# A change to a kernel

A Trainium2 kernel in raw Bass. Each change is traced through the code before it is run; then its result is given, and at the end why.

## The inputs

The reference program's inputs, by name, type and shape:

~~~text
x: float32 [3125, 64]
src: int32 [100000]
dst: int32 [100000]
edge_attr_64: float32 [100000, 64]
edge_type_8: int32 [100000]
edge_weight: float32 [100000]
L0_gnn_W0: float32 [64, 64]
L0_gnn_b0: float32 [64]
L0_gnn_a0: float32 [1, 128]
L0_gnn_ab0: float32 [1]
L0_gnn_W1: float32 [64, 64]
L0_gnn_b1: float32 [64]
L0_gnn_a1: float32 [1, 128]
L0_gnn_ab1: float32 [1]
L0_gnn_W2: float32 [64, 64]
L0_gnn_b2: float32 [64]
L0_gnn_a2: float32 [1, 128]
L0_gnn_ab2: float32 [1]
L1_gnn_u: float32 [16, 64]
L1_gnn_W1a: float32 [128, 128]
L1_gnn_b1a: float32 [128]
L1_gnn_W1b: float32 [128, 64]
L1_gnn_b1b: float32 [64]
L1_gnn_W2a: float32 [192, 128]
L1_gnn_b2a: float32 [128]
L1_gnn_W2b: float32 [128, 64]
L1_gnn_b2b: float32 [64]
L2_gnn_weight: float32 [8, 64, 64]
L2_gnn_self_loop_w: float32 [64, 64]
L3_gnn_W1p: float32 [128, 64]
L3_gnn_b1p: float32 [128]
L3_gnn_W1n: float32 [128, 64]
L3_gnn_b1n: float32 [128]
L3_gnn_W2p: float32 [64, 128]
L3_gnn_b2p: float32 [64]
L3_gnn_W2n: float32 [64, 128]
L3_gnn_b2n: float32 [64]
~~~

## The kernel

This version passes the check below. Parts that the changes do not touch are left out, as marked.

~~~python
import concourse.bass as bass
from concourse import mybir
from contextlib import ExitStack, contextmanager
FP32 = mybir.dt.float32
FP16 = mybir.dt.float16
BF16 = mybir.dt.bfloat16
UINT8 = mybir.dt.uint8
INT32 = mybir.dt.int32
INT16 = mybir.dt.int16
ALU = mybir.AluOpType
ACT = mybir.ActivationFunctionType
AX = mybir.AxisListType
P = 128
N = 3125
# ... lines 15 to 18 left out
TN = 125
NT = N // TN
NPAD = NT * P
ET = 784
# ... lines 23 to 25 left out
BATCH = 4
PRE_JOBS = 8
ET_LOADED = NT * PRE_JOBS * BATCH
# ... lines 29 to 32 left out
NTRIPLE = BINS // SLOTS
NCHUNK = NTRIPLE * NT
NTILE = NCHUNK * SLOTS
LEFT = NTILE * P
FIRST_FETCH = 5
NSLOT = LEFT + EPAD + 2 * P
FIELD = H + 3
REC = H + 7
# ... lines 41 to 46 stand in the diff
MOVED_SEARCH = (10, 8, 8)
SHIFT_BLOCKS, BLOCK_GROUPS = 5, 5
MOVED_DENSE = (range(24), range(23), range(23))
WIN = 25
NWIN = N // WIN
GROUP_WIN = 5
GROUP = GROUP_WIN * WIN
NGROUP = N // GROUP
# ... lines 55 to 100 left out
def semaphores(nc, tag):
    held = []
    def sem(name):
        held.append(nc.alloc_semaphore(f"{tag}_{name}"))
        return held[-1]
    yield sem
    nc.clear_and_free_semaphores(held)
    nc.all_engine_barrier()
class Chain:
    def __init__(self, eng, sem):
        self.eng, self.sem, self.n = eng, sem, 0
# ... lines 112 to 132 left out
class Program:
    def __init__(self, nc, ctx, dram):
        self.nc, self.ctx, self.dram = nc, ctx, dram
        sb = self.sb
        self.x = sb("x", [P, NT, D])
        self.h = sb("h", [P, NT, D])
        self.acc = sb("acc", [P, NT, FIELD])
        self.ident = sb("ident", [P, P])
        self.ident16 = sb("ident16", [P, P], FP16)
        self.lane = sb("lane", [P, RELS])
        self.minus_lane = sb("minus_lane", [P, 1])
        self.bin_lane = sb("bin_lane", [P, BIN_ROWS])
        self.bin_first = sb("bin_first", [P, BINS])
        self.all_rows = sb("all_rows", [P, NT, P], INT16)
        self.tile_first = sb("tile_first", [P, NT, SLOTS])
        self.left_tiles = sb("left_tiles", [1, 1], INT32)
        self.idx = sb("idx", [P, ET_LOADED], INT32)
        self.zero_idx = sb("zero_idx", [P, 2], INT32)
        self.zero_rec = sb("zero_rec", [P, REC])
        self.dinv = sb("dinv", [P, NT, 2])
        self.d_low = sb("d_low", [P, NT])
        self.per_node = sb("per_node", [P, 4, NT])
        self.var = sb("var", [P, NT, 2])
        self.std = sb("std", [P, NT, 2])
        self.ones = sb("ones", [P, P])
        self.z = sb("z", [P, NT, ZROW])
        self.table = sb("table", [P, NT, H])
        self.node_midT = sb("node_midT", [P, NB * P])
        self.node_out = sb("node_out", [P, NB, D])
        self.big = sb("big", [P, NT, H])
        self.weight = {}
        for name, rows, cols in WEIGHTS:
            self.weight[name] = sb("w_" + name, [rows, cols])
        self.psum = ctx.enter_context(nc.psum_tensor("psum", [P, 8, 512], FP32))
        dram_rows = lambda name, rows, cols: nc.dram_tensor(name, (rows, cols), FP32, kind="Internal").ap()
        self.slots = dram_rows("slots", NSLOT, REC)
        self.recs = nc.dram_tensor("recs", (P, NT * STAGED * BATCH, REC), FP32, kind="Internal").ap()
        self.edge_rows = dram_rows("edge_rows", NPAD, H)
        self.x_rows = dram_rows("x_rows", NPAD, D)
        self.piece_rows = nc.dram_tensor("piece_rows", (NPAD, 3 * D), BF16, kind="Internal").ap()
        self.near_rows = dram_rows("near_rows", NPAD, D + 2)
        self.far_rows = dram_rows("far_rows", NPAD, H)
        self.term_rows = dram_rows("term_rows", NPAD, H)
        self.hot_rows = nc.dram_tensor("hot_rows", (NCHUNK, P, SLOTS * P), BF16, kind="Internal").ap()
    def place_slots(self):
        sb = self.sb
        self.slot_lo = sb("slot_lo", [P, NTILE], FP16)
        self.slot_key = sb("slot_key", [P, NTILE])
        self.slot_row = sb("slot_row", [P, NCHUNK], INT32)
        self.slot_dst = sb("slot_dst", [P, NTILE])
        self.slot_w = sb("slot_w", [P, NTILE, 2])
    def sb(self, name, shape, dtype=FP32):
        return self.ctx.enter_context(self.nc.sbuf_tensor(name, shape, dtype))
# ... lines 186 to 192 left out
def score_weights(k, chain, out, product, layer):
    v = k.nc.vector
    chain.link(v.memset(out[:, :], 0.0))
    v.tensor_copy(out[0:D, 0:D], k.weight[f"W0{layer}"][:, :])
    v.memset(out[D:D + 1, D:D + 1], 1.0)
    chain.link(v.tensor_copy(out[D:D + 1, 0:D], k.weight[f"b_0{layer}"][D:D + 1, :]))
    for j, name in enumerate(("a_src", "a_dst")):
        chain.link(v.tensor_tensor(product[:, :], out[:, 0:D], k.weight[f"{name}{layer}"][0:D + 1, :], ALU.mult))
        chain.link(v.tensor_reduce(out[:, D + 1 + j:D + 2 + j], product[:, :], AX.X, ALU.add))
def edge_slots(k, att, meta, keys):
    nc, d = k.nc, k.dram
    with ExitStack() as ctx, semaphores(nc, "es") as sem:
        sb = lambda name, shape, dt=FP32: ctx.enter_context(nc.sbuf_tensor("es_" + name, shape, dt))
# ... lines 206 to 208 left out
        marked, squared = sem("marked"), sem("squared")
# ... lines 210 to 232 left out
        mask, count = sb("mask", [P, 2, ET]), sb("count", [P, 2, ET])
# ... lines 234 to 237 left out
        total, before = sb("total", [P, 1]), sb("before", [P, 2])
# ... lines 239 to 247 left out
        with nc.Block() as block:
            @block.sync
            def _(sp):
# ... lines 251 to 263 left out
                for c in range(0, NCHUNK, FILL):
                    to = k.slots[c * SLOTS * P:(c + FILL) * SLOTS * P, :]
                    sp.dma_start(to.rearrange("(p s) f -> p (s f)", p=P), flat[:, 0:per]).then_inc(k.filled, 16)
            @block.scalar
            def _(act):
                act.wait_ge(ends_ready, 1)
                act.dma_start(att.ends[0, :].rearrange("(p t) -> p t", t=7), low[:, :]).then_inc(ends_out, 16)
                act.dma_start(att.ends[1, :].rearrange("(p t) -> p t", t=7), high[:, :]).then_inc(ends_out, 16)
                act.wait_ge(ends_out, 32)
                act.dma_start(all_low[:, :], att.ends[0, :].partition_broadcast(P)).then_inc(ends_in, 16)
                act.dma_start(all_high[:, :], att.ends[1, :].partition_broadcast(P)).then_inc(ends_in, 16)
                act.wait_ge(loaded, 4 * 16)
                nc.scalar.activation(meta[:, 0:ET, 1], w[:, :], ACT.Relu).then_inc(marked, 1)
                nc.scalar.activation(meta[:, 0:ET, 2], w[:, :], ACT.Relu, scale=-1.0).then_inc(marked, 1)
# ... lines 278 to 302 left out
            def _(pool):
# ... lines 304 to 318 left out
                nc.gpsimd.memset(meta[:, ET:, :], 0.0)
# ... lines 320 to 324 left out
                for j in range(2):
                    nc.gpsimd.dma_start(att.ranges[j, :].rearrange("(p o) -> p o", o=1), ends[0:NWIN, 2 + j:3 + j])\
                        .then_inc(ranges_out, 16)
                pool.wait_ge(ranges_out, 32)
                nc.gpsimd.dma_start(ranges[:, 0:2, :], att.ranges.rearrange("(o a) b -> o a b", o=1)).then_inc(ranges_in, 16)
            @block.vector
            def _(dve):
                v, chain = nc.vector, Chain(dve, step)
                v.memset(k.big[:, :, :], 0.0).then_inc(cleared, 1)
# ... lines 334 to 352 left out
                v.tensor_copy(keys.ramp[:, :], ramp_i[:, :])
                v.tensor_copy(keys.base[:, :], base_i[:, :])
                chain.link(v.tensor_copy(first_t[:, 0:1], first_t_i[:, :]))
                v.tensor_scalar(first_t[:, 1:2], first_t[:, 0:1], WIN - 1.0, None, ALU.add)
                v.memset(keys.s[:, ET:], -1.0)
                v.memset(keys.t[:, ET:], -1.0)
# ... lines 359 to 363 left out
                v.scalar_tensor_tensor(keys.t[:, 0:ET], high_part[:, :], -float(TN), plain_src[:, :], ALU.mult, ALU.add)
                chain.link(v.scalar_tensor_tensor(keys.s[:, 0:ET], high_part[:, :], float(WIN), plain_dst[:, :],
                                                  ALU.mult, ALU.add))
                magic_round(v, chain, window[:, :], plain_dst[:, :], 1.0 / WIN, -0.48)
                chain.link(v.scalar_tensor_tensor(keys.s[:, 0:ET], window[:, :], float(COLS - WIN), keys.s[:, 0:ET],
# ... lines 369 to 377 left out
                v.scalar_tensor_tensor(meta[:, 0:ET, 3], s_tile[:, :], pad, src[:, :], ALU.mult, ALU.add)
                chain.link(v.scalar_tensor_tensor(meta[:, 0:ET, 4], d_tile[:, :], pad, dst[:, :], ALU.mult, ALU.add))
                chain.link(v.tensor_scalar(meta[:, 0:ET, 4], meta[:, 0:ET, 4], 1.0, None, ALU.add))
                chain.link(v.tensor_copy(meta[:, 0:ET, 5], type_i[:, :]))
                chain.link(v.scalar_tensor_tensor(meta[:, 0:ET, 6], d_bin[:, :], -float(SPAN), dst[:, :], ALU.mult, ALU.add))
                chain.link(v.scalar_tensor_tensor(meta[:, 0:ET, 6], meta[:, 0:ET, 5], float(SPAN), meta[:, 0:ET, 6],
                                                  ALU.mult, ALU.add))
                v.memset(meta[:, 0:ET, 0], 1.0)
# ... lines 386 to 421 left out
                unused = (mask[:, 0, :], mask[:, 1, :], count[:, 0, :], count[:, 1, :])
# ... lines 423 to 435 left out
                for i in range(NT + 1):
                    if i >= 1:
                        dve.wait_ge(counted, i)
                        v.copy_predicated(rank[:, :], mask[:, (i - 1) % 2, :].bitcast(INT32),
                                          count[:, (i - 1) % 2, :]).then_inc(chosen, 1)
                    if i < NT:
                        dve.wait_ge(masked, i + 1)
                        v.tensor_tensor_scan(count[:, i % 2, :], same[:, :], mask[:, i % 2, :], carry[:, i:i + 1],
# ... lines 444 to 470 left out
                chain.link(v.tensor_copy(keys.win_bounds[:, :], ranges[:, 2, :]))
# ... lines 472 to 478 left out
            def _(pe):
# ... lines 480 to 487 left out
                for n, tiles in enumerate(batches):
                    for j, t in enumerate(tiles):
# ... lines 490 to 494 left out
                    for j, t in enumerate(tiles):
# ... lines 496 to 503 left out
class StagedRows:
    def __init__(self, k, sem):
        self.k = k
        flat = k.h[:, :, :].rearrange("p t c -> p (t c)")
        size = BATCH * REC
        places = (flat[:, 0:size], flat[:, size:2 * size], k.node_midT[:, 0:size])
        self.rows = [a.rearrange("p (t c) -> p t c", c=REC) for a in places]
        self.moved_in = [sem(f"moved_in{y}") for y in range(RING)]
        self.scattered = [sem(f"scattered{y}") for y in range(RING)]
        self.loads = self.moves = 0
    def load(self, sp):
        i, y = self.loads, self.loads % RING
        if i >= RING:
            sp.wait_ge(self.scattered[y], i // RING * (16 * BATCH))
        sp.dma_start(self.rows[y], self.k.recs[:, i * BATCH:(i + 1) * BATCH, :]).then_inc(self.moved_in[y], 16)
        self.loads += 1
    def scatter(self, pool):
        i, y, k = self.moves, self.moves % RING, self.k
        pool.wait_ge(self.moved_in[y], i // RING * 16 + 16)
        for t in range(BATCH):
            at = (i // STAGED * PRE_JOBS + DIRECT + i % STAGED) * BATCH + t
            pool.indirect_dma_start(k.slots, bass.IndirectOffsetOnAxis(k.idx[:, at:at + 1], 0),
                                    self.rows[y][:, t, :], None).then_inc(self.scattered[y], 16)
        self.moves += 1
    def finish(self, pool):
# ... lines 529 to 541 stand in the diff
        at = slice(y * MARK_LOADS, (y + 1) * MARK_LOADS)
        sp.dma_start(self.marks_now[:, at, :], by_group[:, at, :]).then_inc(self.marks_in[y], 16)
class Keys:
    def __init__(self, k, ctx, sem):
        self.k = k
        rows = lambda j, a: a[0:D, :, :].rearrange("p t c -> p (t c)")[:, j * BATCH * P:(j + 1) * BATCH * P]
        self.attr = [rows(j, k.table) if j < 6 else rows(j - 6, k.h) for j in range(PRE_JOBS)]
        self.attr_in = [sem(f"attr_in{j}") for j in range(PRE_JOBS)]
        sb = lambda name, shape, dt=FP32: ctx.enter_context(k.nc.sbuf_tensor("keys_" + name, shape, dt))
        self.s, self.t = sb("s", [P, ET + PAD_TILES]), sb("t", [P, ET + PAD_TILES])
        self.base = sb("base", [P, NWIN])
        self.ramp, self.win_bounds = sb("ramp", [P, COLS], FP16), sb("win_bounds", [1, NWIN], INT32)
    def load_attr(self, queue, g, j):
        first = (g * PRE_JOBS + j) * (BATCH * P)
        queue.dma_start(self.attr[j], self.k.dram["edge_attr_64"][:, first:first + BATCH * P]).then_inc(self.attr_in[j], 16)
def build_counts(k, att, meta, keys):
    nc = k.nc
    PS_SETS, SIDE_BANKS = 2, 4
    with ExitStack() as ctx:
        sb = lambda name, shape, dt=FP32: ctx.enter_context(nc.sbuf_tensor("bc_" + name, shape, dt))
        key_s, key_t, base_s, ramp, win_bounds = keys.s, keys.t, keys.base, keys.ramp, keys.win_bounds
        sem = ctx.enter_context(semaphores(nc, "bc"))
        lead_ready, lead_used = sem("lead_ready"), sem("lead_used")
        next_ready, next_used = sem("next_ready"), sem("next_used")
# ... lines 566 to 572 stand in the diff
        lead_t = [early[:, y * FIRST + LEAD * COLS:(y + 1) * FIRST].rearrange("p (u c) -> p u c", c=P) for y in range(2)]
        next_s, next_t = sb("next_s", [P, 2, NEXT, COLS], FP16), sb("next_t", [P, 2, NEXT, P], FP16)
# ... lines 575 to 581 stand in the diff
        direct_made, staged_made = sem("direct_made"), sem("staged_made")
        rec_out = [sem(f"rec_out{j}") for j in range(STAGED)]
        side_done, side_taken = sem("side_done"), sem("side_taken")
# ... lines 585 to 592 left out
        def count_cols(g):
            first = g % 2 * GROUP
            return counts[:, g // 2 % 2, :, first:first + GROUP]
        ALL_JOBS = NGROUP * SIDES + PRE_JOBS - SIDES + NMARK
# ... lines 597 to 605 left out
        def last_marks(i):
            job = NGROUP * SIDES + i + PRE_JOBS - SIDES
            return job, 2 * PS_SETS + job % SIDE_BANKS
        def window_range(eng, at):
            word = eng.value_load(win_bounds[0:1, at:at + 1], min_val=PACK * 0 + 1, max_val=PACK * ET + ET // MORE)
            bound = "edge_slots bounds it"
            first = nc.s_assert_within(word >> 9, 0, ET, skip_runtime_bounds_check_because=bound)
            return first, nc.s_assert_within(word & (PACK - 1), 1, ET // MORE, skip_runtime_bounds_check_because=bound)
        def block_count(eng):
            done = nc.alloc_registers("blocks", engines=(eng.engine,))
            nc.regs_mov(done, 1)
            return done, lambda: nc.snap(done, engines=(eng.engine,), min_val=1, max_val=1 + NWIN * ET // MORE)
        with nc.Block() as block:
            @block.vector
            def _(dve):
# ... lines 621 to 632 left out
                done, blocks = block_count(dve)
                for at in range(NWIN):
# ... lines 635 to 642 left out
                    before = blocks()
# ... lines 644 to 651 left out
            def _(pe):
                def products(y, tiles, from_s, from_t, start, used):
# ... lines 654 to 670 left out
                def turn_marks(g, i, job, bank, mark_sum=False):
# ... lines 672 to 674 left out
                    for t in range(a, b):
                        last = nc.tensor.matmul(k.psum[0:GROUP, bank, (t - a) * P:(t - a + 1) * P], above[:, t, :],
# ... lines 677 to 681 left out
                done, blocks = block_count(pe)
                for at in range(NWIN):
# ... lines 684 to 690 left out
                    products(y, LEAD, lead_s[z], lead_t[z], True, lead_used)
                    pe.wait_ge(next_ready, at + 1)
                    products(y, NEXT, next_s[:, z, :, :], next_t[:, z, :, :], False, next_used)
                    before = blocks()
                    with pe.Fori(0, steps) as i:
                        pe.wait_ge(more_ready, before + i)
                        pe.sem_inc(fence, 1)
                        products(y, MORE, more_s, more_t, False, more_used)
# ... lines 699 to 702 left out
                    for n, x in enumerate(sides(g, w)):
# ... lines 704 to 707 left out
                for i in range(NMARK):
                    turn_marks(NGROUP - 1, i, *last_marks(i))
            @block.scalar
            def _(act):
                def take_window(g, w):
                    act.wait_ge(summed, g * GROUP_WIN + w + 1)
                    if w == 0 and g % 2 == 0 and g >= 4:
                        act.wait_ge(counts_out[g // 2 % 2], g // 4 * 16)
# ... lines 716 to 720 left out
                def take_rec(g, j):
# ... lines 722 to 728 left out
                                         ACT.Copy).then_inc(side_taken, 1)
                    first = (g * PRE_JOBS + j) * BATCH
                    nc.scalar.activation(rec[:, j, :, H:REC], meta[:, first:first + BATCH, :], ACT.Copy)\
# ... lines 732 to 740 stand in the diff
                    act.wait_ge(evacuated, (g + 1) * GROUP_WIN)
                    nc.scalar.activation(above[:, :, :], count_cols(g), ACT.Sign).then_inc(above_ready, 1)
                nc.scalar.preload_act_table(ACT.Copy)
                for g in range(NGROUP):
# ... lines 745 to 752 left out
                for i in range(NMARK):
                    take_marks(NGROUP - 1, i, *last_marks(i))
            @block.gpsimd
            def _(pool):
                pool.wait_ge(k.filled, 16 * (NCHUNK // FILL))
# ... lines 758 to 760 left out
                for g in range(NGROUP):
# ... lines 762 to 773 left out
            def _(sp):
                by_source = att.counts.rearrange("(t p) c -> p t c", p=P)
                def store_rec(g, j):
                    if j < DIRECT:
                        sp.wait_ge(direct_made, g * DIRECT + j + 1)
                    else:
                        sp.wait_ge(staged_made, g * STAGED + j - DIRECT + 1)
                        first = (g * STAGED + j - DIRECT) * BATCH
# ... lines 782 to 788 stand in the diff
                    cols = (g + 1) * GROUP - first
                    sp.dma_start(by_source[:, :, first:first + cols], counts[:, y, :, 0:cols]).then_inc(counts_out[y], 16)
                for g in range(NGROUP):
                    for j in REC_ORDER:
                        store_rec(g, j)
                        if g + 1 < NGROUP:
                            keys.load_attr(sp, g + 1, j)
                    if g:
                        store_marks(g - 1)
                    if g % 2 or g == NGROUP - 1:
                        store_counts(g)
                store_marks(NGROUP - 1)
# ... lines 801 to 807 stand in the diff
    nc = k.nc
# ... lines 809 to 814 stand in the diff
        shift_2 = k.big[:, :, :].rearrange("p t c -> p (t c)")
        marks, marks_in, staged = att.marks_now, att.marks_in, att.staged
        s_all = k.psum_cols(0, GROUP, NPAD)
        s_max, e_top, e_max = (sb(n, [GROUP, NGROUP]) for n in ("s_max", "e_top", "e_max"))
        shifts = sb("shifts", [P, SHIFT_BLOCKS, 2, BLOCK_GROUPS])
        shifts_t = sb("shifts_t", [2 * BLOCK_GROUPS, SHIFT_BLOCKS, P])
        s_low, s_rest = sb("s_low", [P, NT]), sb("s_rest", [P, NT])
        counts, probs = sb("counts", [P, N]), sb("probs", [P, N])
        tops = sb("tops", [P, NPAD])
        products = (tops[0:GROUP, :], k.acc[0:GROUP, :, :].rearrange("p t c -> p (t c)")[:, 0:NPAD])
        nodes_of = lambda a: a.rearrange("p (t c) -> p t c", c=P)[:, :, 0:TN]
        chunk = [slice(a, b) for a, b in zip(CUTS, CUTS[1:])]
        least_in, least_out, scored, spread = sem("least_in"), sem("least_out"), sem("scored"), sem("spread")
        marks_used, step = sem("marks_used"), sem("step")
        shifts_made, shifts_turned, shifts_copied = sem("shifts_made"), sem("shifts_turned"), sem("shifts_copied")
        rows_out = sem("rows_out")
        shifts_in = [sem(f"shifts_in{y}") for y in range(SHIFT_BLOCKS)]
# ... lines 832 to 844 left out
        with nc.Block() as block:
            @block.sync
            def _(sp):
                def load_counts(s, c):
# ... lines 849 to 854 stand in the diff
                for c in range(NQ):
                    load_counts(0, c)
                for _ in range(MOVED_SEARCH[layer] - len(late[1:])):
                    staged.load(sp)
                for s in range(NT):
                    for c in range(NQ):
                        if c == 1 and s in MOVED_DENSE[layer]:
                            staged.load(sp)
# ... lines 863 to 866 left out
            def _(dve):
# ... lines 868 to 870 left out
                if layer:
# ... lines 872 to 874 left out
                    for j, to in enumerate((s, d)):
# ... lines 876 to 886 left out
                chain.link(v.tensor_scalar(k.d_low[:, :], d, k.weight[f"b_att{layer}"][:, :], low, ALU.add, ALU.add))
# ... lines 888 to 891 left out
                if layer:
# ... lines 893 to 895 left out
                if not last_layer:
                    v.memset(floor[0:D, :], 0.0)
                    v.memset(floor[D:D + 1, :], 1e-16)
# ... lines 899 to 916 stand in the diff
                        v.scalar_tensor_tensor(shifts[0:GROUP, y, 1, :], d_group, SLOPE, e_max[:, at],
                                               ALU.mult, ALU.subtract).then_inc(shifts_made, 1)
                def top(s, c):
# ... lines 920 to 923 left out
                def mask(s, c):
                    cols = chunk[c]
                    dve.wait_ge(raised, s * NQ + c + 1 + NQ)
                    dve.wait_ge(counts_in[c], s * 16 + 16)
                    dve.wait_ge(used, s * NQ + c + 1)
# ... lines 929 to 940 stand in the diff
                        mask(*back(s, c))
                mask(NT - 1, NQ - 2)
                mask(NT - 1, NQ - 1)
# ... lines 944 to 955 left out
            def _(act):
# ... lines 957 to 961 left out
                def take_sums(c):
                    act.wait_ge(used, (NT - 1) * NQ + c + 1 + NQ)
                    cols = slice(CUTS[c], LAST_HALF if c == NQ - 1 else CUTS[c + 1])
                    if last_layer:
                        nc.scalar.activation(sums_t[:, cols], sums[:, cols], ACT.Copy).then_inc(sums_taken, 1)
                    else:
# ... lines 968 to 981 stand in the diff
                if not last_layer:
                    act.wait_ge(w_ready, 1)
                for s in range(NT):
# ... lines 985 to 989 left out
            def _(pool):
                for _ in range(MOVED_SEARCH[layer] + len(MOVED_DENSE[layer])):
                    staged.scatter(pool)
                if last_layer:
                    staged.finish(pool)
            @block.tensor
            def _(pe):
# ... lines 997 to 1000 left out
                                 start=True, stop=True).then_inc(least_out, 1)
                pe.wait_ge(scored, 1)
                for t in range(NT):
# ... lines 1004 to 1013 stand in the diff
                def add_up(s, c):
                    pe.wait_ge(masked, s * NQ + c + 1 + NQ)
# ... lines 1016 to 1033 left out
                if layer:
# ... lines 1035 to 1045 left out
def edge_fetches(kind):
    return {"edges": range(0), "near": range(0), "far": range(FIRST_FETCH, NCHUNK, 2)}[kind]
def looked_columns(kind):
    return lambda c: (SLOTS - 1 if c in edge_fetches(kind) else SLOTS) * P
def edge_pass(k, tag, kind, pieces, table, width, cols, sem, ring, aside=None, act_aside=None):
# ... lines 1051 to 1056 left out
    FETCH_NO, FETCH_SLOTS = {c: n for n, c in enumerate(FETCHES)}, 6
# ... lines 1058 to 1061 left out
    with ExitStack() as ctx:
        sb = lambda name, shape, dt=FP32: ctx.enter_context(nc.sbuf_tensor(f"{tag}_{name}", shape, dt))
# ... lines 1064 to 1086 left out
        left_dst = k.big[:, :, :].rearrange("p t c -> p (t c)").bitcast(BF16)[:, 0:NPAD].rearrange("p (t c) -> p t c", c=P)
# ... lines 1088 to 1105 left out
        with nc.Block() as block:
            @block.sync
            def _(sp):
# ... lines 1109 to 1118 left out
                def store_hot(b):
                    for c in range(b * FILL, (b + 1) * FILL):
# ... lines 1121 to 1123 left out
                if edges:
                    for b in range(NCHUNK // FILL):
                        if b >= LOADS:
                            sp.wait_ge(rows_taken, (b - LOADS + 1) * FILL)
                        done = b * FILL - (LOADS + 1) * FILL
# ... lines 1129 to 1135 left out
                    for b in range(NCHUNK // FILL - LOADS + 1, NCHUNK // FILL):
                        store_hot(b)
                    for y in range(HOT_SLOTS):
                        sp.wait_ge(hot_io[y], 16 * len(range(y, NCHUNK, HOT_SLOTS)))
                else:
                    for n in range(NCHUNK):
# ... lines 1142 to 1159 left out
            def _(pool):
# ... lines 1161 to 1168 left out
                for n, c in enumerate(FETCHES):
# ... lines 1170 to 1183 left out
            def _(dve):
                v, chain = nc.vector, Chain(dve, step)
                def describe(b):
                    got = rec[:, b % LOADS, :, :]
                    at = slice(b * FILL * SLOTS, (b + 1) * FILL * SLOTS)
                    i, triple = b * FILL % NT, b * FILL // NT
                    from_bin = k.bin_first[:, triple * SLOTS:(triple + 1) * SLOTS].unsqueeze(1).broadcast_to([P, FILL, SLOTS])
                    by_chunk = lambda a: a.rearrange("p (t s) -> p t s", s=SLOTS)
                    dve.wait_ge(rec_in[b % LOADS], 16 * (b // LOADS + 1))
                    first = k.tile_first[:, i:i + FILL, :].rearrange("p t s -> p (t s)")
# ... lines 1194 to 1196 left out
                    v.tensor_copy(k.slot_row[:, b * FILL:(b + 1) * FILL], by_chunk(got[:, :, H + 3])[:, :, SLOTS - 1])
                    v.tensor_tensor(k.slot_lo[:, at], got[:, :, H + 3], first, ALU.subtract).then_inc(described, 1)
                def hot_target(c):
                    if c >= DST_SLOTS:
                        dve.wait_ge(added, c - DST_SLOTS + 1)
                    if edges and c % FILL == 0:
                        dve.wait_ge(described, c // FILL + 1)
# ... lines 1204 to 1217 left out
                def message(c):
                    got = looked(c)
                    if edges:
                        if c >= SUM_SLOTS:
                            dve.wait_ge(msg_made, c - SUM_SLOTS + 1)
                        part = c % FILL * SLOTS
                        v.tensor_tensor(sums[:, c % SUM_SLOTS, :, :], got, rec[:, c // FILL % LOADS, part:part + SLOTS, 0:FIELD],
# ... lines 1225 to 1369 left out
            def _(pe):
                def spell(c):
                    pe.wait_ge(described, c // FILL + 1)
# ... lines 1373 to 1460 left out
        sb = lambda name, shape, dt=FP32: ctx.enter_context(nc.sbuf_tensor(f"{tag}_{name}", shape, dt))
# ... lines 1462 to 1740 left out
class StepPhase:
    def __init__(self, k, tag):
        self.k, self.tag = k, tag
        self.inputs, self.w_out, self.mid_bias, self.cols = [], None, None, 0
        self.before = self.prepare = self.complete = self.take = self.finish = None
        self.pool_prepare = None
        self.first_roots = 0
        self.value = self.parts = self.rest = None
        self.stores, self.loads = [], None
        self.fold = False
    def steps(self, i):
        return slice(i * NB, (i + 1) * NB)
    def build(self, signal):
# ... lines 1754 to 1765 left out
        with ExitStack() as ctx:
            sem = lambda name: signal(f"{tag}_{name}")
            step, staged, turned, copied = sem("step"), sem("staged"), sem("turned"), sem("copied")
# ... lines 1769 to 1797 left out
            with nc.Block() as block:
# ... lines 1799 to 1829 left out
                def _(pe):
                    def turn(i):
                        if self.prepare or self.pool_prepare:
                            pe.wait_ge(staged, i + 1)
# ... lines 1834 to 1933 left out
                def _(pool):
                    if self.pool_prepare:
                        pool.wait_ge(self.begun, 1)
                        for i in range(NSTEP):
                            self.pool_prepare(i).then_inc(staged, 1)
# ... lines 1939 to 1949 left out
def norm_sums(phase, chain, i, signal):
    k, v, at = phase.k, phase.k.nc.vector, phase.steps(i)
    mean, spread, h, square = k.per_node[:, 0, at], k.per_node[:, 1, at], k.h[:, at, :], k.big[:, at, 0:D]
# ... lines 1953 to 1963 left out
class Ring:
    FIRST_RECORDS, RECORD_LOADS, HOT_SLOTS = 3, 5, 8
    def __init__(self, k, ctx, sem, tag, edges=False, hot_cols=None):
        sb = lambda name, shape, dt=FP32: ctx.enter_context(k.nc.sbuf_tensor(f"{tag}_{name}", shape, dt))
        self.k, self.edges = k, edges
        self.hot_cols = hot_cols or (lambda c: SLOTS * P)
        self.rows_in, self.rows_stores = sem("rows_in"), 0
        self.left_rec, self.left_in = sb("left_rec", [P, REC]), sem("left_in")
        self.hot_src = sb("hot_src", [P, self.HOT_SLOTS, SLOTS * P], BF16)
        self.hot_io = [sem(f"hot_io{y}") for y in range(self.HOT_SLOTS)]
        if edges:
            self.rec = sb("rec", [P, self.RECORD_LOADS, FILL * SLOTS, REC])
            self.rec_in = [sem(f"rec_in{y}") for y in range(self.RECORD_LOADS)]
    def load_records(self, sp, b):
        first, at = b * FILL * SLOTS * P, b % self.RECORD_LOADS
        source = self.k.slots[first:first + FILL * SLOTS * P, :]
# ... lines 1980 to 2000 left out
def edge_table(k, pieces, sem, ring):
# ... lines 2002 to 2017 left out
    phase.before, phase.prepare, phase.take = before, prepare, take
    phase.complete = lambda dve, chain, i: norm_rows(phase, chain, i).then_inc(phase.staged, 1)
    phase.value, phase.rest = (lambda i: k.table[:, phase.steps(i), :]), (lambda i: k.big[:, phase.steps(i), :])
# ... lines 2021 to 2023 left out
def node_mlp(k, pieces, sem, ring):
# ... lines 2025 to 2048 left out
    phase.before, phase.pool_prepare, phase.take = before, pool_prepare, take
    phase.finish = lambda dve, chain, i: norm_rows(phase, chain, i)
    phase.value, phase.rest = (lambda i: k.x[:, phase.steps(i), :]), (lambda i: k.big[:, phase.steps(i), 0:D])
# ... lines 2052 to 2056 left out
def near_table(k, pieces, sem, ring):
    phase, v = StepPhase(k, "st"), k.nc.vector
    phase.inputs, phase.w_out, phase.cols = [(lambda t: k.x[:, t, :], D, None)], k.weight["Wself"][:, :], D
    def before(dve, chain):
        parts, rest = [pieces[:, :, n, D:D + 2] for n in range(3)], k.big[:, :, D:D + 2]
# ... lines 2062 to 2078 left out
    phase.before, phase.take, phase.loads = before, take, loads
    phase.finish = lambda dve, chain, i: norm_rows(phase, chain, i)
    phase.value, phase.rest = (lambda i: k.x[:, phase.steps(i), :]), (lambda i: k.big[:, phase.steps(i), 0:D])
# ... lines 2082 to 2090 left out
def gcn_mid(k, pieces, sem, ring):
# ... lines 2092 to 2104 left out
    phase.before, phase.take = before, take
    phase.prepare = lambda dve, chain, i: gcn_sum(phase, chain, i, minus).then_inc(phase.staged, 1)
    phase.value, phase.rest = (lambda i: k.table[:, phase.steps(i), :]), (lambda i: k.big[:, phase.steps(i), :])
# ... lines 2108 to 2124 left out
    phase.before, phase.take = before, take
# ... lines 2126 to 2128 left out
INPUTS = {
    "x": [NPAD, D], "src": [P, ET], "dst": [P, ET], "dst_rows": [ET // 7, 7, P],
    "src_rank": [P, ET], "dst_rank": [P, ET], "type_rank": [P, ET], "weight_rank": [P, ET],
    "edge_attr_64": [D, ET_LOADED * P],
}
for layer in range(3):
    INPUTS.update({f"L0_gnn_W{layer}": [D, D], f"L0_gnn_b{layer}": [D], f"L0_gnn_a{layer}": [2, D],
                   f"L0_gnn_ab{layer}": [1]})
# ... lines 2137 to 2141 left out
    "L3_gnn_b2p": [D], "L3_gnn_b2n": [D],
})
INTS = ("src", "dst", "dst_rows", "src_rank", "dst_rank", "type_rank")
# ... lines 2145 to 2161 stand in the diff
            edge_table(k, pieces, sem, ring)
            def node_sums(pool):
                pool.tensor_copy(k.z[:, :, 0:D], k.x[:, :, :])
                pool.tensor_tensor(k.h[:, :, :], k.x[:, :, :], over_tiles(k.weight["b_2b"][:, :], NT), ALU.add)
            edge_pass(k, "ep", "edges", pieces, k.edge_rows, H, FIELD, sem, ring, aside=node_sums)
        with nc.sbuf_tensor("node_pieces", [P, NT, 3, D], BF16) as pieces, ExitStack() as held, semaphores(nc, "rp") as sem:
            ring = Ring(k, held, sem, "rp", hot_cols=relation_hot_cols)
            node_mlp(k, pieces, sem, ring)
            relation_pass(k, pieces, sem, ring)
        with nc.sbuf_tensor("near_pieces", [P, NT, 3, D + 2], BF16) as pieces, ExitStack() as held, semaphores(nc, "sp") as sem:
            ring = Ring(k, held, sem, "sp", hot_cols=looked_columns("near"))
# ... lines 2173 to 2179 left out
            edge_pass(k, "sp", "near", pieces, k.near_rows, D + 2, H, sem, ring, act_aside=far_terms)
        with nc.sbuf_tensor("far_pieces", [P, NT, 3, H], BF16) as pieces, ExitStack() as held, semaphores(nc, "sq") as sem:
            ring = Ring(k, held, sem, "sq", hot_cols=looked_columns("far"))
            gcn_mid(k, pieces, sem, ring)
            edge_pass(k, "sq", "far", pieces, k.far_rows, H, H, sem, ring)
        with semaphores(nc, "gf") as sem:
            gcn_finish(k, out, sem)
def layout(inputs):
# ... lines 2188 to 2200 left out
    got["x"] = got["x"].reshape(NPAD, D)
# ... lines 2202 to 2208 left out
    got["edge_attr_64"] = np.zeros((D, ET_LOADED, P), attr.dtype)
    got["edge_attr_64"][:, :ET] = attr.reshape(P, ET, D).transpose(2, 1, 0)
    got["edge_attr_64"] = got["edge_attr_64"].reshape(D, ET_LOADED * P)
# ... lines 2212 to 2220 left out
    return {name: got.get(name, a.get(name)) for name in INPUTS}
def kernel(**inputs):
# ... lines 2223 to 2226 left out
    dram = {name: nc.dram_tensor("in_" + name, tuple(shape), INT32 if name in INTS else FP32, kind="ExternalInput").ap()
            for name, shape in INPUTS.items()}
    out = nc.dram_tensor("out", (NPAD, D), FP32, kind="ExternalOutput").ap()
    program(nc, dram, out)
    return run(nc, [arrays], core_ids=[0]).results[0]["out"].reshape(NT, P, D)[:, :TN].reshape(N, D)
~~~

## The check

Each version is built for the chip and then run in the instruction-level simulator with its race detector on. The run must end, and the outputs must be finite and agree with the reference within bounds. A version can fail by a data race, a semaphore race, a deadlock, NaN or inf, wrong values, a read of memory that it has not written, or a refusal by the build. The simulator fills memory that was never written with NaN and refuses most reads of bytes that still belong to an earlier tile.

## Change 1, to the kernel above

~~~diff
--- before.py
+++ after.py
@@ -41,6 +41,7 @@
 META = REC - H
 RING = 3
 MARK_LOADS = 5
+FIRST_HELD = 20
 FILL = 5
 DIRECT = 4
 STAGED = PRE_JOBS - DIRECT
@@ -529,13 +530,18 @@
         for y in range(RING):
             pool.wait_ge(self.scattered[y], 16 * BATCH * len(range(y, self.moves, RING)))
 class Attention:
-    def __init__(self, k):
+    def __init__(self, k, ctx, sem):
         nc = k.nc
         self.counts = nc.dram_tensor("edge_counts", (NPAD, NPAD), FP32, kind="Internal").ap()
         self.marks = nc.dram_tensor("edge_marks", (N, NPAD), UINT8, kind="Internal").ap()
         self.shift_rows = nc.dram_tensor("shift_rows", (SHIFT_BLOCKS, 2, N // SHIFT_BLOCKS), FP32, kind="Internal").ap()
         self.ends = nc.dram_tensor("tile_ends", (2, ET), FP32, kind="Internal").ap()
         self.marks_in, self.marks_now = [], None
+        self.marks_out, self.held_out = sem("marks_out"), sem("held_out")
+        self.last_marks = ctx.enter_context(nc.sbuf_tensor("last_marks", [GROUP, NPAD], UINT8))
+        in_big = k.big[0:GROUP, :, :].rearrange("p t c -> p (t c)").bitcast(UINT8)
+        self.held = {g: in_big[:, n * NPAD:(n + 1) * NPAD] for n, g in enumerate(range(FIRST_HELD, NGROUP - 1))}
+        self.held[NGROUP - 1] = self.last_marks[:, :]
         self.ranges = nc.dram_tensor("tile_ranges", (2, NWIN), FP32, kind="Internal").ap()
     def load_marks(self, sp, y):
         by_group = self.marks.rearrange("(g p) c -> p g c", p=GROUP)
@@ -566,7 +572,7 @@
         more_ready, more_used = sem("more_ready"), sem("more_used")
         summed, evacuated, above_ready, fence = sem("summed"), sem("evacuated"), sem("above_ready"), sem("fence")
         ident_ready = sem("ident_ready")
-        counts_out, marks_out = [sem("counts_out0"), sem("counts_out1")], sem("marks_out")
+        counts_out, marks_out = [sem("counts_out0"), sem("counts_out1")], att.marks_out
         early = k.acc[:, :, :].rearrange("p t c -> p (t c)").bitcast(FP16)
         FIRST = LEAD * (COLS + P)
         lead_s = [early[:, y * FIRST:y * FIRST + LEAD * COLS].rearrange("p (u c) -> p u c", c=COLS) for y in range(2)]
@@ -575,7 +581,6 @@
         more_s, more_t = sb("more_s", [P, MORE, COLS], FP16), sb("more_t", [P, MORE, P], FP16)
         counts, above = sb("counts", [P, 2, NT, 2 * GROUP]), sb("above", [P, NT, GROUP], FP16)
         ident = sb("ident", [P, P], FP16)
-        marks = sb("marks", [GROUP, NPAD], UINT8)
         ps = [k.psum_cols(2 * y, P, COLS) for y in range(PS_SETS)]
         rec = sb("rec", [P, PRE_JOBS, BATCH, REC])
         attr, attr_in = keys.attr, keys.attr_in
@@ -732,9 +737,14 @@
                         .then_inc(direct_made if j < DIRECT else staged_made, 1)
                 def take_marks(g, i, job, bank):
                     a, b = MARK_CHUNKS[i]
-                    if i == 0 and g:
+                    if i == 0 and 0 < g < FIRST_HELD:
                         act.wait_ge(marks_out, g * 16)
+                    if i == 0 and g == FIRST_HELD:
+                        act.wait_ge(k.filled, 16 * (NCHUNK // FILL))
+                    if i == 0 and g == NGROUP - 1:
+                        act.wait_ge(marks_out, FIRST_HELD * 16)
                     act.wait_ge(side_done, job + 1)
+                    marks = att.held.get(g, att.last_marks[:, :])
                     nc.scalar.activation(marks[:, a * P:b * P], k.psum[0:GROUP, bank, 0:(b - a) * P], ACT.Copy)\
                         .then_inc(side_taken, 1)
                 def find_above(g):
@@ -782,7 +792,8 @@
                         sp.dma_start(k.recs[:, first:first + BATCH, :], rec[:, j, :, :]).then_inc(rec_out[j - DIRECT], 16)
                 def store_marks(g):
                     sp.wait_ge(side_taken, (g + 1) * SIDES + PRE_JOBS if g < NGROUP - 1 else ALL_JOBS)
-                    sp.dma_start(att.marks[g * GROUP:(g + 1) * GROUP, :], marks[:, :]).then_inc(marks_out, 16)
+                    sp.dma_start(att.marks[g * GROUP:(g + 1) * GROUP, :], att.held.get(g, att.last_marks[:, :]))\
+                        .then_inc(att.held_out if g in att.held else marks_out, 16)
                 def store_counts(g):
                     sp.wait_ge(evacuated, (g + 1) * GROUP_WIN)
                     y, first = g // 2 % 2, g // 2 * 2 * GROUP
@@ -801,7 +812,7 @@
                 pairs = (NGROUP + 1) // 2
                 for y in range(2):
                     sp.wait_ge(counts_out[y], 16 * len(range(y, pairs, 2)))
-                sp.wait_ge(marks_out, 16 * NGROUP)
+                sp.wait_ge(marks_out, 16 * FIRST_HELD)
                 for j in range(STAGED):
                     sp.wait_ge(rec_out[j], 16 * NGROUP)
 def attention_layer(k, layer, att):
@@ -809,6 +820,8 @@
     tag, last_layer = f"a{layer}", layer == 2
     PER_BANK = 7
     BLOCK_NODES = BLOCK_GROUPS * GROUP
+    blocks = [SHIFT_BLOCKS - 1, *range(SHIFT_BLOCKS - 1)] if layer == 0 else list(range(SHIFT_BLOCKS))
+    groups = [g for y in blocks for g in range(y * BLOCK_GROUPS, (y + 1) * BLOCK_GROUPS)]
     with ExitStack() as ctx, semaphores(nc, tag) as sem:
         sb = lambda name, shape, dt=FP32: ctx.enter_context(nc.sbuf_tensor(f"{tag}_{name}", shape, dt))
         shift_1 = k.table[:, :, :].rearrange("p t c -> p (t c)")
@@ -849,6 +862,8 @@
                     sp.dma_start(counts[:, chunk[c]], att.counts[s * P:(s + 1) * P, chunk[c]]).then_inc(counts_in[c], 16)
                 late = range(NGROUP // MARK_LOADS) if layer == 0 else ()
                 for y in late:
+                    if y == FIRST_HELD // MARK_LOADS:
+                        sp.wait_ge(att.held_out, 16 * (NGROUP - FIRST_HELD))
                     att.load_marks(sp, y)
                     if y:
                         staged.load(sp)
@@ -899,18 +914,21 @@
                     score_weights(k, chain, w_next, w_score, layer + 1)
                     dve.sem_inc(w_ready, 1)
                 dve.wait_ge(spread, 1)
-                for g in range(NGROUP):
-                    if layer == 0 and g % MARK_LOADS == 0:
+                for n, g in enumerate(groups):
+                    if layer == 0 and g < FIRST_HELD and g % MARK_LOADS == 0:
                         dve.wait_ge(marks_in[g // MARK_LOADS], 16)
-                    if g >= 2:
-                        dve.wait_ge(marks_used, g - 1)
-                    v.tensor_tensor_reduce(out=nodes_of(products[g % 2]), in0=nodes_of(marks[:, g, :]), in1=nodes_of(s_all),
+                    if layer == 1 and g == FIRST_HELD:
+                        dve.wait_ge(marks_in[g // MARK_LOADS], 16)
+                    if n >= 2:
+                        dve.wait_ge(marks_used, n - 1)
+                    group = att.held[g] if layer == 0 and g in att.held else marks[:, g, :]
+                    v.tensor_tensor_reduce(out=nodes_of(products[n % 2]), in0=nodes_of(group), in1=nodes_of(s_all),
                                            scale=1.0, scalar=0.0, op0=ALU.mult, op1=ALU.max,
                                            accum_out=s_max[:, g:g + 1]).then_inc(marks_used, 1)
                     if g % BLOCK_GROUPS == BLOCK_GROUPS - 1:
                         y, at = g // BLOCK_GROUPS, slice(g + 1 - BLOCK_GROUPS, g + 1)
                         d_group = k.d_low[0:GROUP, at]
-                        dve.wait_ge(marks_used, g + 1)
+                        dve.wait_ge(marks_used, n + 1)
                         chain.link(v.tensor_tensor(e_top[:, at], s_max[:, at], d_group, ALU.add))
                         chain.link(v.scalar_tensor_tensor(e_max[:, at], e_top[:, at], SLOPE, e_top[:, at], ALU.mult, ALU.max))
                         v.tensor_tensor(shifts[0:GROUP, y, 0, :], d_group, e_max[:, at], ALU.subtract)
@@ -929,12 +947,12 @@
                     v.scalar_tensor_tensor(probs[:, cols], tops[:, cols], 1.0, counts[:, cols], ALU.min, ALU.mult)\
                         .then_inc(masked, 1)
                 for c in range(NQ):
+                    if c == 2:
+                        mask(0, 0)
+                        mask(0, 1)
                     for y in range(CUTS[c] // BLOCK_NODES, -(-CUTS[c + 1] // BLOCK_NODES)):
                         dve.wait_ge(shifts_in[y], 32)
                     top(0, c)
-                    if c == 2:
-                        mask(0, 0)
-                        mask(0, 1)
                 for s in range(1, NT):
                     for c in range(NQ):
                         top(s, c)
@@ -968,14 +986,16 @@
                         nc.scalar.activation(sums_t[:, cols], sums[:, cols], ACT.Relu, bias=floor[:, 0:1])\
                             .then_inc(sums_taken, 1)
                 nc.scalar.preload_act_table(ACT.Exp)
-                for y in range(SHIFT_BLOCKS):
-                    act.wait_ge(shifts_turned, y + 1)
+                if layer == 0:
+                    act.wait_ge(att.held_out, 16 * (NGROUP - FIRST_HELD))
+                for n, y in enumerate(blocks):
+                    act.wait_ge(shifts_turned, n + 1)
                     nc.scalar.activation(shifts_t[:, y, :], k.psum[0:2 * BLOCK_GROUPS, 7, 0:P], ACT.Copy)\
                         .then_inc(shifts_copied, 1)
-                    act.wait_ge(shifts_copied, y + 1)
+                    act.wait_ge(shifts_copied, n + 1)
                     act.dma_start(att.shift_rows[y, :, :].rearrange("a (g p) -> (a g) p", p=GROUP), shifts_t[:, y, 0:GROUP])\
                         .then_inc(rows_out, 16)
-                    act.wait_ge(rows_out, 16 * (y + 1))
+                    act.wait_ge(rows_out, 16 * (n + 1))
                     for to, row in ((shift_1, 0), (shift_2, 1)):
                         act.dma_start(to[:, y * BLOCK_NODES:(y + 1) * BLOCK_NODES],
                                       att.shift_rows[y, row, :].partition_broadcast(P)).then_inc(shifts_in[y], 16)
@@ -1004,10 +1024,10 @@
                     last = nc.tensor.transpose(k.psum[:, t // 4, t % 4 * P:t % 4 * P + P],
                                                k.z[:, t, D + 1:D + 2].broadcast_to([P, P]), k.ident[:, :])
                 last.then_inc(spread, 1)
-                for y in range(SHIFT_BLOCKS):
-                    pe.wait_ge(shifts_made, y + 1)
-                    if y:
-                        pe.wait_ge(shifts_copied, y)
+                for n, y in enumerate(blocks):
+                    pe.wait_ge(shifts_made, n + 1)
+                    if n:
+                        pe.wait_ge(shifts_copied, n)
                     nc.tensor.transpose(k.psum[0:2 * BLOCK_GROUPS, 7, 0:P],
                                         shifts[:, y, :, :].rearrange("p a g -> p (a g)"), k.ident[:, :])\
                         .then_inc(shifts_turned, 1)
@@ -2145,17 +2165,19 @@
 def program(nc, dram, out):
     with ExitStack() as ctx:
         k = Program(nc, ctx, dram)
-        with ExitStack() as early, semaphores(nc, "fl") as sem:
-            k.filled = sem("filled")
-            meta = early.enter_context(nc.sbuf_tensor("meta", [P, ET_LOADED, META], FP32))
-            att, keys = Attention(k), Keys(k, early, sem)
-            edge_slots(k, att, meta, keys)
-            build_counts(k, att, meta, keys)
-        with nc.sbuf_tensor("marks_now", [GROUP, NGROUP, NPAD], UINT8) as att.marks_now, semaphores(nc, "am") as sem:
-            att.marks_in = [sem(f"marks_in{y}") for y in range(NGROUP // MARK_LOADS)]
-            att.staged = StagedRows(k, sem)
-            for layer in range(3):
-                attention_layer(k, layer, att)
+        with ExitStack() as marked, semaphores(nc, "mk") as mark_sem:
+            att = Attention(k, marked, mark_sem)
+            with ExitStack() as early, semaphores(nc, "fl") as sem:
+                k.filled = sem("filled")
+                meta = early.enter_context(nc.sbuf_tensor("meta", [P, ET_LOADED, META], FP32))
+                keys = Keys(k, early, sem)
+                edge_slots(k, att, meta, keys)
+                build_counts(k, att, meta, keys)
+            with nc.sbuf_tensor("marks_now", [GROUP, NGROUP, NPAD], UINT8) as att.marks_now, semaphores(nc, "am") as sem:
+                att.marks_in = [sem(f"marks_in{y}") for y in range(NGROUP // MARK_LOADS)]
+                att.staged = StagedRows(k, sem)
+                for layer in range(3):
+                    attention_layer(k, layer, att)
         k.place_slots()
         with nc.sbuf_tensor("edge_pieces", [P, NT, 3, FIELD], BF16) as pieces, ExitStack() as held, semaphores(nc, "ep") as sem:
             ring = Ring(k, held, sem, "ep", edges=True)
~~~

### Trace

**1. Hunks in order.**
- `FIRST_HELD = 20`.
- `Attention.__init__` takes `ctx, sem`. It gains the semaphores `marks_out` and `held_out`, the SBUF tensor `last_marks` [125, 3200] UINT8, and `held`, which maps groups to views of `k.big` or to `last_marks`.
- `build_counts` takes `att.marks_out` and drops its own `marks` buffer.
- `take_marks` has new waits and a chosen destination.
- `store_marks` has a chosen source and a chosen semaphore.
- The closing SP wait falls from 16*NGROUP to 16*FIRST_HELD.
- `attention_layer` gains `blocks` and `groups`. In layer 0 block 4 comes first.
- SP waits on `held_out` before mark load 4.
- The DVE group loop is counted by n, and layer 0 reads `att.held` for groups 20 to 24.
- `mask(0, 0)` and `mask(0, 1)` move ahead of the shift waits of chunk 2.
- The ACT and PE shift loops follow `blocks`, and ACT waits on `held_out`.
- `program` gains the outer scope `marked`/`mk`.

**2. Shapes of `held`.** N = 3125, TN = 125, NT = 25, NPAD = 3200, GROUP = 125, NGROUP = 25. H is left out. `Keys.attr` needs six slices of 512 columns from `k.table`, so 25*H is at least 3072. With H = 128, `k.big` has 25*128*4 = 12800 bytes per partition. `range(20, 24)` gives n = 0..3, so the views end at 4*3200 = 12800, an exact fit. Group 24 takes `last_marks`. The UINT8 view is a rearrange followed by a bitcast, and `left_dst` has the same form with BF16. ACT writes one-byte SBUF elements, for which any start address is aligned. All views start at partition 0.

**3. Does ACT overwrite `k.big` while it still feeds the slot fill?** `v.memset(k.big[:, :, :], 0.0)` happens in `edge_slots`. The fill DMAs increment `k.filled` by 16 for each of NCHUNK//FILL trips. The definition of `flat` is left out. At g = 20, i = 0, ACT runs `act.wait_ge(k.filled, 16 * (NCHUNK // FILL))`, the full total. Groups 21 to 23 follow on the same queue. The pool waits for the same value earlier, and `k.filled` lives in `fl`, which outlasts `build_counts`. This closes on the printed lines. Use of `k.big` in left-out lines of `build_counts` cannot be judged.

**4. Reuse of `last_marks`.** Group 0 needs no wait. Group 1 waits for `marks_out` >= 16, group 19 for 304. Each write waits for every earlier store, so at most one store of this buffer is in flight. Groups 20 to 23 go to `k.big`. Group 24 waits for 320, which is all the stores of 0 to 19. Does that deadlock? SP issues `store_marks(19)` in trip 20, after `store_rec(20, j)`, which needs only records that precede ACT's final marks. The earlier code waited there for 384, a later point. No cycle arises.

**5. Semaphore totals.** `marks_out` gets 20 increments of 16, or 320, and SP's closing wait is 16*20 = 320. `held_out` gets groups 20, 21, 22, 23 and 24, or 80, and both waits on it are 16*(25-20) = 80. Only full totals are awaited on `held_out`, so five DMAs sharing it are harmless; the Trainium skill's DMA page warns about partial counts. The five stores may still be in flight when `build_counts` ends. Its `clear_and_free_semaphores` covers `bc` only, and both semaphores now belong to `mk`, cleared after the attention layers. SP and ACT have passed 80 in layer 0 by then.

**6. DRAM marks.** `load_marks` for y = 0..3 reads groups 0 to 19 after SP's 320 wait. For y = 4, `if y == FIRST_HELD // MARK_LOADS` gives 4, and SP waits for 80 before reading groups 20 to 24. Ordered.

**7. DVE group loop in layer 0.** `groups` = 20..24, 0..19. For n = 0..4, `att.held[g]` is read. ACT wrote it in `build_counts`, before the `bc` clear and `all_engine_barrier`. Columns 0 to 3199 come from the `MARK_CHUNKS` pieces, whose table is left out and unchanged. At n = 1 there is no `marks_used` wait, since the product buffers differ. At n = 2 the wait is 1, freeing `products[0]`. At n = 4, g = 24 ends block 4 and waits for `marks_used` 5. At n = 5, g = 0 waits for `marks_in[0]`; g = 5, 10 and 15 wait for the next three. The last, n = 24, is g = 19, waiting for 25. The columns of `s_max`, `e_top` and `d_low` go by g, while the counts go by n.

**8. Does the shift DMA destroy held marks before they are read?** `shift_2` is `k.big`. Block 4 writes floats 2500..3124, bytes 10000..12499, inside group 23's bytes 9600..12799. The later blocks write bytes 0..9999, over the other held groups. The DVE reads are awaited by `dve.wait_ge(marks_used, n + 1)` with 5. Then come `shifts_made` 1, PE `shifts_turned` 1, ACT `shifts_copied` 1, the row store, `rows_out` 16, and only then the broadcast DMA. All four held views in `k.big` are read before the first byte is replaced. The stores that read the same bytes are covered by ACT's `held_out` wait before the loop. Both readers are closed.

**9. PE and ACT counting.** PE's trips wait for `shifts_made` 1..5 and for `shifts_copied` 1..4 before reusing bank 7. The DVE produces blocks in the same order: 4, 0, 1, 2, 3. `shifts[:, y]`, `shift_rows[y]` and `shifts_in[y]` go by y on every engine. `s_all` takes 3200 columns, banks 0 to 6, so bank 7 stays separate.

**10. Layers 1 and 2.** Layer 0 no longer awaits `marks_in[4]`. Layer 1 does, at `g == FIRST_HELD`, before reading `marks[:, 20, :]`; groups 21 to 24 and layer 2 follow on the DVE. `marks_in` belongs to `am`, which spans the layers.

**11. Moved masks: can they deadlock?** The old order was top(0,2), mask(0,0), mask(0,1). The new order runs both masks before the shift waits and top(0,2). `mask(0, 1)` waits for `raised`, `counts_in[1]` and `used`. Counts are loaded by SP after its `held_out` wait, and that wait is met by the stores already issued in `build_counts`. ACT's shift loop needs only `shifts_made` results, all issued by the DVE before the tops. The raising lines on ACT, the body of `top` and the initial NQ counts are left out. The printed indices tie (0,0) and (0,1) to tops already issued, and nothing printed ties them to top(0,2). The masks use chunk 0 and 1 columns, which do not depend on chunk 2's shifts. No cycle is shown.

**12. Scopes and space.** `marked` opens before `early` and closes after the layers, so allocation stays nested. `k.place_slots()` comes after the release. `last_marks` replaces a buffer of equal size in `build_counts`, and adds 3200 bytes in `edge_slots` and in the attention layers, beside `marks_now` at 80000. The totals cannot be formed, because `WEIGHTS` and several tensors are left out. `Attention` is built before `k.filled` exists but does not touch it.

**13. Weighing.** No printed line gives a fault. The riskiest access is the DVE read of held marks in `k.big` against the shift broadcast into the same bytes; `dve.wait_ge(marks_used, n + 1)`, followed by the `shifts_made` chain and ACT's `held_out` wait, closes it. The remaining doubts are the unseen SBUF total, unseen uses of `k.big`, and the unseen producers of `raised` and `used`. The forecast is a pass.

Verdict before the run: it passes the check (chance of passing: 82 in 100).

### Result

The version passed the check. It also gave the right result on a Trainium2 chip.

## Why change 1 passed

A near version failed with a semaphore race:

~~~text
SemaphoreRace: Activation (I-24454) waits for semaphore $100 mk_marks_out >= 320, which can be met by SP (I-26265) (incremented it to 320) and also by SP (I-26333) (incremented it to 368): on hardware the wait may pass after either.
~~~

From that version to this one:

~~~diff
--- before.py
+++ after.py
@@ -538,5 +538,5 @@
         self.ends = nc.dram_tensor("tile_ends", (2, ET), FP32, kind="Internal").ap()
         self.marks_in, self.marks_now = [], None
-        self.marks_out = sem("marks_out")
+        self.marks_out, self.held_out = sem("marks_out"), sem("held_out")
         self.last_marks = ctx.enter_context(nc.sbuf_tensor("last_marks", [GROUP, NPAD], UINT8))
         in_big = k.big[0:GROUP, :, :].rearrange("p t c -> p (t c)").bitcast(UINT8)
@@ -794,5 +794,5 @@
                     sp.wait_ge(side_taken, (g + 1) * SIDES + PRE_JOBS if g < NGROUP - 1 else ALL_JOBS)
                     sp.dma_start(att.marks[g * GROUP:(g + 1) * GROUP, :], att.held.get(g, att.last_marks[:, :]))\
-                        .then_inc(marks_out, 16)
+                        .then_inc(att.held_out if g in att.held else marks_out, 16)
                 def store_counts(g):
                     sp.wait_ge(evacuated, (g + 1) * GROUP_WIN)
@@ -864,5 +864,5 @@
                 for y in late:
                     if y == FIRST_HELD // MARK_LOADS:
-                        sp.wait_ge(att.marks_out, 16 * NGROUP)
+                        sp.wait_ge(att.held_out, 16 * (NGROUP - FIRST_HELD))
                     att.load_marks(sp, y)
                     if y:
@@ -988,5 +988,5 @@
                 nc.scalar.preload_act_table(ACT.Exp)
                 if layer == 0:
-                    act.wait_ge(att.marks_out, 16 * NGROUP)
+                    act.wait_ge(att.held_out, 16 * (NGROUP - FIRST_HELD))
                 for n, y in enumerate(blocks):
                     act.wait_ge(shifts_turned, n + 1)
~~~

The easiest place to break is the last use of `last_marks`. Group 24 writes the buffer that the store of group 19 reads, and ACT guards it with `act.wait_ge(marks_out, FIRST_HELD * 16)`, that is 320.

In this version `.then_inc(att.held_out if g in att.held else marks_out, 16)` lets only groups 0 to 19 raise `marks_out`: 20 * 16 = 320. The wait is on the full total and cannot pass before store 19 has landed. Groups 20 to 24 raise `held_out` to 80, and only 80 is awaited.

The near version sent every store to `marks_out`. Stores of groups 20 to 23 do not wait for store 19, so SP could already have issued them. The message shows 320 reached by one SP store and 368 = 23 * 16 by a later one, likely groups 19 and 22. Part of the later increments could fill the count while store 19 still reads.

The rule is in the message and in the Trainium skill's DMA page: completion is not FIFO per issuing engine, and two DMAs in flight on one semaphore can meet a wait early. Before the change, each group's marks waited for all earlier stores, so one store at most was in flight.

The trace in hindsight. The forecast was right. Steps 4 and 5 decided it: `marks_out` ends at 320, exactly what group 24 and SP await, and `held_out` ends at 80, awaited only in full. Step 4 did not say that the split of semaphores is what makes 320 safe; step 13 ranked the bytes of `k.big` as riskier, and step 8 closes those correctly. The pass settles, for the build and simulator, the doubts of step 12 on space, step 3 on unseen uses of `k.big`, and step 11 on `raised` and `used`; these rested on left-out lines. The H = 128 of step 2 was an inference.

To carry over. When a change lets further DMA stores start without waiting for the earlier ones, check that any wait below the final total counts only DMAs that must be done; here a second semaphore for the held groups keeps 320 a full total.
